# A change to a kernel

A Trainium2 kernel in raw Bass. Each change is traced through the code before it is run; then its result is given, and at the end why.

## The inputs

From the reference program:

~~~python
kernel_name = 'mk_gps_d4_gnn_r16_1f8160'
~~~

The reference program's inputs, by name, type and shape:

~~~text
x: float32 [3125, 256]
src: int32 [50000]
dst: int32 [50000]
edge_weight: float32 [50000]
L0_gnn_W: float32 [256, 256]
L0_gnn_att_src: float32 [4, 64]
L0_gnn_att_dst: float32 [4, 64]
L0_gnn_bias: float32 [256]
L0_gnn_gamma: float32 [256]
L0_gnn_beta: float32 [256]
L0_mix_w_qkv: float32 [256, 768]
L0_mix_b_qkv: float32 [768]
L0_mix_kln_g: float32 [32]
L0_mix_kln_b: float32 [32]
L0_mix_vln_g: float32 [32]
L0_mix_vln_b: float32 [32]
L0_mix_w1: float32 [256, 256]
L0_mix_b1: float32 [256]
L0_mix_w2: float32 [256, 256]
L0_mix_b2: float32 [256]
L0_ffn_gate_w: float32 [256, 8]
L0_ffn_gate_b: float32 [8]
L0_ffn_W1: float32 [8, 256, 512]
L0_ffn_b1: float32 [8, 512]
L0_ffn_W2: float32 [8, 512, 256]
L0_ffn_b2: float32 [8, 256]
L1_gnn_c1_w1: float32 [256, 256]
L1_gnn_c1_b1: float32 [256]
L1_gnn_c1_w2: float32 [256, 256]
L1_gnn_c1_b2: float32 [256]
L1_gnn_c1_g: float32 [256]
L1_gnn_c1_b: float32 [256]
L1_gnn_bn1_g: float32 [256]
L1_gnn_bn1_b: float32 [256]
L1_gnn_c2_w1: float32 [256, 256]
L1_gnn_c2_b1: float32 [256]
L1_gnn_c2_w2: float32 [256, 256]
L1_gnn_c2_b2: float32 [256]
L1_gnn_c2_g: float32 [256]
L1_gnn_c2_b: float32 [256]
L1_gnn_bn2_g: float32 [256]
L1_gnn_bn2_b: float32 [256]
L1_mix_W_qkv: float32 [256, 384]
L1_mix_W_out: float32 [128, 256]
L1_mix_b_out: float32 [256]
L1_ffn_Wg: float32 [256, 8]
L1_ffn_bg: float32 [8]
L1_ffn_bias: float32 [8]
L1_ffn_W1: float32 [8, 256, 512]
L1_ffn_b1: float32 [8, 512]
L1_ffn_W2: float32 [8, 512, 256]
L1_ffn_b2: float32 [8, 256]
L2_gnn_W: float32 [256, 256]
L2_gnn_att_src: float32 [8, 32]
L2_gnn_att_dst: float32 [8, 32]
L2_gnn_bias: float32 [256]
L2_gnn_gamma: float32 [256]
L2_gnn_beta: float32 [256]
L2_mix_W_qkv: float32 [256, 768]
L2_mix_b_qkv: float32 [768]
L2_mix_W_out: float32 [256, 256]
L2_mix_b_out: float32 [256]
L2_ffn_attention_mask: float32 [8, 1, 1, 256]
L2_ffn_wr: float32 [256, 1]
L2_ffn_br: float32 [1]
L2_ffn_w1: float32 [256, 1024]
L2_ffn_b1: float32 [1024]
L2_ffn_w2: float32 [1024, 256]
L2_ffn_b2: float32 [256]
L3_gnn_W1: float32 [256, 512]
L3_gnn_b1: float32 [512]
L3_gnn_W2: float32 [512, 512]
L3_gnn_b2: float32 [512]
L3_gnn_W3: float32 [512, 256]
L3_gnn_b3: float32 [256]
L3_mix_wq: float32 [256, 256]
L3_mix_wk: float32 [256, 256]
L3_mix_wv: float32 [256, 256]
L3_mix_wo: float32 [256, 256]
L3_mix_bo: float32 [256]
L3_mix_ln_k_g: float32 [64]
L3_mix_ln_k_b: float32 [64]
L3_mix_ln_v_g: float32 [64]
L3_mix_ln_v_b: float32 [64]
L3_ffn_Wr: float32 [256, 8]
L3_ffn_br: float32 [8]
L3_ffn_ln_g: float32 [8, 256]
L3_ffn_ln_b: float32 [8, 256]
L3_ffn_W1: float32 [8, 256, 1024]
L3_ffn_b1: float32 [8, 1024]
L3_ffn_W2: float32 [8, 1024, 256]
L3_ffn_b2: float32 [8, 256]
~~~

## The kernel

This version passes the check below. Parts that the changes do not touch are left out, as marked.

~~~python
import numpy as np
import concourse.bass as bass
from concourse import mybir
from contextlib import ExitStack
F32 = mybir.dt.float32
BF16 = mybir.dt.bfloat16
U16 = mybir.dt.uint16
I32 = mybir.dt.int32
ALU = mybir.AluOpType
ACT = mybir.ActivationFunctionType
AX = mybir.AxisListType.X
N, D, E = 3125, 256, 50000
P, T = 125, 25
# ... lines 14 to 26 left out
    def put(self, name, *key, by=1):
        v = self.value[name] = self.value.get(name, 0) + by
        assert v < 32000, name
        if key:
            self.steps[key] = (name, v)
        return self.sem(name), by
    def land(self, name, *key):
        return self.put(name, *key, by=16)
    def of(self, *key):
        name, v = self.steps.get(key, ("none", 1))
        return self.sem(name), v
    def last(self, name):
        return self.sem(name), self.value[name]
class Banks:
    def __init__(self, aps):
        self.aps, self.where = aps, {}
# ... lines 43 to 47 left out
    def take(self, *key, lo=0, hi=8):
        self.n += 1
        i = lo + self.n % (hi - lo)
        before, self.held[i], self.where[key] = self.held[i], key, i
        return self.aps[i], before
    def of(self, *key):
        return self.aps[self.where.get(key, 0)]
class Count:
# ... lines 56 to 59 left out
    memset = iota = affine_select = dma_start = indirect_dma_start = drain = wait_ge = then_inc = __call__
    def value_load(self, *a, **k):
        return 0
def bcast(v, n, k=1):
    s = list(v.shape)
    return v.unsqueeze(k).broadcast_to(s[:k] + [n] + s[k:])
def rows(v, n):
    return v.rearrange("(t p) f -> p t f", p=n)
def program(nc, inp, out):
    ctx = ExitStack()
    book = Book(lambda name: ctx.enter_context(nc.semaphore(name)))
    put, land, of, last = book.put, book.land, book.of, book.last
    arena = ctx.enter_context(nc.sbuf_tensor("arena", [128, WORDS], F32))
    banks = Banks([ctx.enter_context(nc.psum_tensor(f"bank{i}", [128, 512], F32)) for i in range(8)])
    def at(off, *dims, p=P, dt=F32):
        n = int(np.prod(dims))
        words = n if dt in (F32, I32) else (n + 1) // 2
        assert off + words <= WORDS, (off, words)
        v = arena[0:p, off:off + words]
        if dt != F32:
            v = v.bitcast(dt)
            v = v[:, 0:n]
        if len(dims) == 2:
            v = v.rearrange("p (a b) -> p a b", a=dims[0])
        elif len(dims) == 3:
            v = v.rearrange("p (a b c) -> p a b c", a=dims[0], b=dims[1])
        return v
    def dd(name, shape, dt=F32):
        return nc.dram_tensor(name, shape, dt, kind="Internal").ap()
    def vec_n(name):
        src = inp[name] if len(inp[name].shape) == 1 else inp[name].rearrange("a b -> (a b)")
# ... lines 91 to 102 left out
    X = at(X0, T, D)
    XN = at(XN0, T, D)
    XT = at(S0, 2, N, p=128)
    ident = at(K0, 128, p=128)
# ... lines 107 to 116 left out
    PV = SM + 250
    SLOTS, NT = 256, 32
    upper = at(PV, P)
# ... lines 120 to 123 left out
    MAGIC = 12582912.0
    XNT, SUM = dd("XNT", [N + 256, D]), dd("SUM", [N + 256, D])
    ROW = dd("ROW", [T, P])
    zeros, nowhere = at(PV + 367, 128, p=128), at(PV + 495, 1, p=128)
    def consts_pool(e):
        e.memset(zeros, 0.0).then_inc(*put("const"))
        e.memset(ident, 0.0).then_inc(*put("const"))
        e.memset(ones, 1.0).then_inc(*put("const"))
        e.memset(upper, 1.0).then_inc(*put("const"))
# ... lines 133 to 135 left out
        e.affine_select(out=ident, in_=ident, compare_op=ALU.not_equal, fill=1.0, base=0, pattern=[[-1, 128]],
                        channel_multiplier=1).then_inc(*put("const"))
        e.affine_select(out=tri, in_=ones[0:P, 0:P], compare_op=ALU.is_gt, fill=0.0, base=0, pattern=[[-1, P]],
                        channel_multiplier=1).then_inc(*put("const"))
        e.affine_select(out=upper, in_=upper, compare_op=ALU.is_gt, fill=0.0, base=0, pattern=[[1, P]],
                        channel_multiplier=-1).then_inc(*put("const"))
        for m, c in ((bmask32, 32), (bmask64, 64)):
            v = m.rearrange("p (b c) -> p b c", c=c)
            e.affine_select(out=v, in_=v, compare_op=ALU.is_ge, fill=0.0, base=0, pattern=[[-c, 128 // c], [0, c]],
                            channel_multiplier=1).then_inc(*put("const"))
            e.wait_ge(*last("const"))
            e.affine_select(out=v, in_=v, compare_op=ALU.is_ge, fill=0.0, base=c - 1,
                            pattern=[[c, 128 // c], [0, c]], channel_multiplier=-1).then_inc(*put("const"))
        for e8 in range(8):
            e.memset(iota8[:, e8:e8 + 1], float(8 - e8)).then_inc(*put("const"))
        e.iota(iota128.bitcast(I32), pattern=[[1, 128]], base=0, channel_multiplier=0).then_inc(*put("const"))
        e.iota(nowhere.bitcast(I32), pattern=[[1, 1]], base=N + 1, channel_multiplier=1).then_inc(*put("const"))
        e.iota(place1.bitcast(I32), pattern=[[1, 1]], base=1, channel_multiplier=1).then_inc(*put("const"))
        e.iota(kti, pattern=[[1, NT]], base=0, channel_multiplier=0).then_inc(*put("const", "consts"))
    def consts_dve(e):
        e.wait_ge(*of("consts"))
        e.tensor_copy(iota128, iota128.bitcast(I32)).then_inc(*put("const_v"))
        e.tensor_copy(nowhere, nowhere.bitcast(I32)).then_inc(*put("const_v"))
        e.tensor_copy(place1, place1.bitcast(I32)).then_inc(*put("const_v"))
# ... lines 160 to 168 stand in the diff
                *land("clear", "clear"))
        e.wait_ge(*of("clear"))
    HALVES = ((0, 13), (13, 25))
    def norm_tiles_dve(e, g, src, dst, by=None):
        for i, (t0, t1) in enumerate(HALVES):
            for t in range(t0, t1):
                if by:
                    e.wait_ge(*of(*by(t)))
                ins = e.bn_stats(st6[:, t, :], src[:, t, :])
# ... lines 178 to 189 left out
            for t in range(t0, t1):
                if t % 2 == 0:
                    e.tensor_scalar(dst[:, t, :], src[:, t, :], mv[:, t, 0:1], rs[:, t:t + 1], ALU.subtract,
                                    ALU.mult).then_inc(*put("norm_v", g, "tile", t))
    def norm_tiles_act(e, g, src, dst):
        for i, (t0, t1) in enumerate(HALVES):
# ... lines 196 to 198 left out
            for t in range(t0, t1):
                if t % 2:
                    e.activation(dst[:, t, :], src[:, t, :], ACT.Identity, bias=rs2[:, t:t + 1],
                                 scale=rs[:, t:t + 1]).then_inc(*put("norm_s", g, "tile", t))
    def turn_pe(e, g, src, ready):
# ... lines 204 to 214 left out
    def turn_dve(e, g, dst):
        for c, (n0, w) in enumerate(CH):
            e.wait_ge(*of(g, "turn", c, 0))
            e.tensor_copy(dst[:, 0, n0:n0 + w], banks.of(g, "turned", c, 0)[:, 0:w]).then_inc(
                *put("turn_v", g, "turned", c, 0))
    def turn_act(e, g, dst):
        for c, (n0, w) in enumerate(CH):
            e.wait_ge(*of(g, "turn", c, 1))
            e.activation(dst[:, 1, n0:n0 + w], banks.of(g, "turned", c, 1)[:, 0:w], ACT.Copy).then_inc(
# ... lines 224 to 232 left out
    def lin_n_pe(e, g, srcT, k, W, f, tiles, f0=0, bias=None, sem="lin_p"):
# ... lines 234 to 244 left out
    def add_x_dve(e, g, t, sem):
        e.wait_ge(*of(g, "mm", t))
        e.tensor_tensor(X[:, t, :], banks.of(g, "out", t)[0:P, 0:D], X[:, t, :], ALU.add).then_inc(
# ... lines 248 to 269 left out
    def heads_dve(e, g, heads, tmp, bias=None):
# ... lines 271 to 282 left out
        def centre(u):
# ... lines 284 to 289 left out
            e.tensor_reduce(s1, vv, AX, ALU.add).then_inc(*put("heads_v"))
# ... lines 291 to 293 left out
            e.tensor_tensor(vv, vv, bcast(s1, c, 2), ALU.subtract).then_inc(*put("heads_v", g, "centred", u))
        def spread(u):
            v, vv, tt, tv, s1, s2, s3, gg, bb = unit_of(u, heads, tmp)
            e.wait_ge(*of(g, "squared", u))
            e.tensor_reduce(s2, tv, AX, ALU.add).then_inc(*put("heads_v", g, "summed", u))
            e.wait_ge(*last("heads_v"))
            e.tensor_scalar(s2, s2, 1.0 / c, 1e-5, ALU.mult, ALU.add).then_inc(*put("heads_v", g, "spread", u))
        def scale(u):
# ... lines 302 to 305 left out
            e.tensor_tensor(vv, vv, bcast(s3, c, 2), ALU.mult).then_inc(*put("heads_v"))
            e.wait_ge(*last("heads_v"))
            e.tensor_tensor(vv, vv, bcast(gg, n), ALU.mult).then_inc(*put("heads_v"))
            e.wait_ge(*last("heads_v"))
            e.tensor_tensor(vv, vv, bcast(bb, n), ALU.add).then_inc(*put("heads_v", g, "headed", u))
# ... lines 311 to 321 left out
    def heads_act(e, g, heads, tmp, bias=False):
        def make(t0):
            for k in range(2):
                for t in range(t0, min(T, t0 + 5)):
                    if t % 2 and not bias:
                        e.wait_ge(*of(g + "kv"[k], "mm", t))
                        e.activation((kN, vN)[k][:, t, :], banks.of(g + "kv"[k], "out", t)[0:P, 0:D],
                                     ACT.Copy).then_inc(*put("heads_s", g + "kv"[k], "out", t))
# ... lines 330 to 349 left out
        for t0 in range(0, T, 5):
# ... lines 351 to 389 left out
    def queries_act(e, g, ci, bq=None):
        n0, w = CH[ci]
        for oo in range(2):
# ... lines 393 to 399 left out
            else:
                ins = e.activation(qc[ci % 2][:, oo, 0:w], banks.of(g, "q", ci, oo)[:, 0:w], ACT.Identity,
                                   bias=bq[:, oo:oo + 1])
# ... lines 403 to 409 left out
    def l0_mix_sp(e):
        for i, name in enumerate(("wq0", "wk0", "wv0")):
            e.dma_start(mixW[i], mat(inp[name])).then_inc(*land("mix_w"))
# ... lines 413 to 447 left out
    def l0_mix_act(e):
        g = "m0"
        heads_act(e, g, 8, XN, bias=True)
        for ci, (n0, w) in enumerate(CH):
            queries_act(e, g, ci, m0bq)
            for oo in range(2):
# ... lines 454 to 456 left out
                e.activation(m0hc[ci % 2][:, oo, 0:w], banks.of(g, "h", ci, oo)[:, 0:w], ACT.Gelu,
                             bias=m0b1[:, oo:oo + 1]).then_inc(*put("mix_s", g, "h", ci, oo))
# ... lines 459 to 552 left out
        ps, before = banks.take(g, "ctx")
# ... lines 554 to 658 left out
    def l2_mix_pe(e):
# ... lines 660 to 681 left out
        ps, before = banks.take(g, "norms")
# ... lines 683 to 687 left out
        for ci, (n0, w) in enumerate(CH):
# ... lines 689 to 693 left out
            for oo in range(2):
# ... lines 695 to 697 left out
                for kk in range(4):
                    lhs = (m2kv[:, kk, oo * 128:(oo + 1) * 128] if kk < 2
# ... lines 700 to 714 left out
    def l2_mix_act(e):
        g = "m2"
        def take(x, dst):
            for t in range(T):
                if t % 2:
                    e.wait_ge(*of(g + x, "mm", t))
                    if x == "v":
                        e.wait_ge(*of(g, "turn", len(CH) - 1, 1))
                    e.activation(dst[:, t, :], banks.of(g + x, "out", t)[0:P, 0:D], ACT.Copy).then_inc(
                        *put("mix_s", g + x, "out", t))
# ... lines 725 to 746 left out
        for ci, (n0, w) in enumerate(CH):
            i = ci % 2
            for oo in range(2):
# ... lines 750 to 752 left out
                e.activation(m2vc[i][:, oo, 0:w], banks.of(g, "at", ci, oo)[:, 0:w], ACT.Identity,
                             bias=m2bvt[:, oo:oo + 1]).then_inc(*put("mix_s", g, "at", ci, oo))
# ... lines 755 to 758 left out
        def take(x, dst, f):
            for t in range(T):
                if t % 2 == 0:
                    e.wait_ge(*of(g + x, "mm", t))
                    if x == "v" and t == 0:
                        e.wait_ge(*of(g, "turn", len(CH) - 1, 1))
                    e.tensor_tensor(dst[:, t, :], banks.of(g + x, "out", t)[0:P, 0:D], m2b[:, f:f + D],
                                    ALU.add).then_inc(*put("mix_v", g + x, "out", t))
# ... lines 767 to 825 left out
    def settle(e, ins, sem, *key):
        ins.then_inc(*put(sem, *key))
        e.wait_ge(*last(sem))
# ... lines 829 to 880 left out
        for t0 in range(0, T, 5):
# ... lines 882 to 901 left out
        for i, t0 in enumerate(range(0, T, 5)):
# ... lines 903 to 931 left out
        ps, before = banks.take(g, "logits")
# ... lines 933 to 941 left out
        for key, lhs in (("R", upper), ("TO", ones[0:P, 0:P])):
# ... lines 943 to 947 left out
        ps, before = banks.take(g, "rows_")
# ... lines 949 to 996 left out
    def moe_act(e, m):
# ... lines 998 to 1002 left out
        for k in range(NT):
            b1 = m.W[k % 3][:, 2 * m.hid + m.hp * D:2 * m.hid + m.hp * D + m.hp]
            for oo in range(m.hp):
# ... lines 1006 to 1008 left out
                e.activation(m.H[k % 2][:, oo, :], banks.of(g, "h", k, oo)[:, 0:SLOTS], m.fn,
                             bias=b1[:, oo:oo + 1]).then_inc(*put("moe_a", g, "h", k, oo))
    def moe_top2(e, m, V):
        src = V
        for r in range(2):
            dst, top = ((m.sel, m.m1), (m.o1, m.x1))[r]
# ... lines 1015 to 1019 left out
            if r == 0:
                settle(e, e.scalar_tensor_tensor(out=m.V2, in0=m.sel, scalar=-3e38, in1=V, op0=ALU.mult, op1=ALU.add),
                       "moe_v")
                src = m.V2
        settle(e, e.tensor_tensor(m.V2, m.sel, m.o1, ALU.add), "moe_v", m.g, "picked")
    def moe_dve(e, m):
# ... lines 1026 to 1028 left out
        ps = banks.of(g, "logits")[0:P, 0:200].rearrange("p (t e) -> p t e", e=8)
# ... lines 1030 to 1070 left out
        settle(e, e.scalar_tensor_tensor(out=m.R, in0=bcast(m.st, T), scalar=float(SLOTS), in1=m.R, op0=ALU.mult,
                                         op1=ALU.add), "moe_v")
# ... lines 1073 to 1079 left out
        settle(e, e.scalar_tensor_tensor(out=m.slo, in0=m.shi, scalar=-128.0, in1=m.sl, op0=ALU.mult, op1=ALU.add), "moe_v")
        shi, slo, wi = (v.rearrange("p i t -> p (i t)") for v in (m.shi, m.slo, m.wi))
        e.wait_ge(*of(g, "table"))
        e.tensor_tensor(m.lo1, bcast(iota128[0:P, :], 2 * T), bcast(slo, 128, 2), ALU.is_equal).then_inc(*put("moe_v"))
        e.tensor_tensor(m.hi1, bcast(iota128[0:P, 0:64], 2 * T), bcast(shi, 64, 2), ALU.is_equal).then_inc(*put("moe_v"))
# ... lines 1085 to 1095 left out
        ps = banks.of(g, "rows_")
        e.wait_ge(*of(g, "partmm", 1))
        e.tensor_scalar(m.rno, ps[:, 0:64], 1.0, None, ALU.subtract).then_inc(*put("moe_v"))
        e.wait_ge(*last("moe_v"))
        settle(e, e.scalar_tensor_tensor(out=m.rid, in0=ps[:, 64:128], scalar=float(P), in1=m.rno, op0=ALU.mult, op1=ALU.add),
               "moe_v")
# ... lines 1102 to 1107 left out
        for i in range(3):
            e.tensor_tensor(m.part1[i], m.hi1, bcast(m.wb[i].rearrange("p i t -> p (i t)"), 64, 2), ALU.mult).then_inc(
# ... lines 1110 to 1145 left out
        for i, t0 in enumerate(range(0, T, 5)):
# ... lines 1147 to 1159 left out
    def l2_ffn_sp(e):
# ... lines 1161 to 1163 left out
        vec_t(e, f2b1, inp["L2_ffn_b1"]).then_inc(*land("half_w"))
        e.dma_start(f2b2, vec_n("L2_ffn_b2")).then_inc(*land("half_w"))
        e.dma_start(f2W1, mat(inp["L2_ffn_w1"])).then_inc(*land("half_w"))
        e.dma_start(f2W2, mat(inp["L2_ffn_w2"])).then_inc(*land("half_w", "f2", "loads"))
# ... lines 1168 to 1170 left out
        e.dma_start(f2row, row_of(0, 0, N).partition_broadcast(P)).then_inc(*land("row", "f2", "row"))
    def l2_ffn_pe(e):
        g = "f2"
        ps, before = banks.take(g, "w")
# ... lines 1175 to 1182 left out
        ps, before = banks.take(g, "wT")
# ... lines 1184 to 1186 left out
        e.transpose(ps[0:T, 0:P], f2wN, ident[0:P, 0:P]).then_inc(*put("half_p", g, "wTmm"))
# ... lines 1188 to 1208 left out
    def l2_ffn_act(e):
        g = "f2"
        for ci, (n0, w) in enumerate(CH):
            for oo in range(8):
# ... lines 1213 to 1215 left out
                e.activation(f2H[ci % 2][:, oo, 0:w], banks.of(g, "h", ci, oo)[:, 0:w], ACT.Gelu_apprx_tanh,
                             bias=f2b1[:, oo:oo + 1]).then_inc(*put("half_s", g, "h", ci, oo))
    def l2_ffn_dve(e):
# ... lines 1219 to 1225 left out
        e.tensor_tensor(X, X, XN, ALU.add).then_inc(*put("half_v"))
        e.wait_ge(*of(g, "row"))
        n = 0
        for ci, (n0, w) in enumerate(CH):
            t0, t1 = n0 // P, (n0 + w) // P
            for t in range(t0, t1):
                sc, lo, hi = f2wN[:, t:t + 1], t * P, (t + 1) * P
                e.wait_ge(*last("half_v"))
                if t:
                    e.tensor_scalar(f2jk[:, 0:lo], f2row[:, 0:lo], sc, None, ALU.is_ge, ALU.add,
                                    accum_out=f2r[:, 0, t:t + 1]).then_inc(*put("half_v"))
                e.wait_ge(*last("half_v"))
                e.tensor_scalar(f2jk[:, lo:N], f2row[:, lo:N], sc, None, ALU.is_gt, ALU.add,
                                accum_out=f2r[:, 1, t:t + 1]).then_inc(*put("half_v"))
                e.wait_ge(*last("half_v"))
                e.scalar_tensor_tensor(out=f2jk[:, lo:hi], in0=f2row[:, lo:hi], scalar=sc, in1=tri, op0=ALU.is_equal,
# ... lines 1242 to 1248 left out
            for t in range(t0, t1):
                y = f2Y[n % 2]
                n += 1
                e.wait_ge(*of(g, "ymm", t))
                settle(e, e.tensor_tensor(y, banks.of(g, "y", t)[0:P, 0:D], f2b2, ALU.add), "half_v", g, "y", t)
                e.scalar_tensor_tensor(out=X[:, t, :], in0=y, scalar=f2cf[:, t:t + 1], in1=X[:, t, :], op0=ALU.mult,
                                       op1=ALU.add).then_inc(*put("half_v", g, "x", "done", t))
# ... lines 1256 to 1262 stand in the diff
    sRf, sRb = at(Q0 + 2496, 512, p=ROWS), at(Q0 + 3008, 512, p=ROWS)
    sB = [at(Q0 + 3520 + ROWS * i, ROWS, p=8) for i in range(4)]
    ncnt, nempty, ndinv = at(Q0 + 3936, T), at(Q0 + 3961, T), at(Q0 + 3986, T)
    J128 = at(Q0 + 4011, 128, p=128)
# ... lines 1267 to 1300 stand in the diff
        e.affine_select(out=J128, in_=J128, compare_op=ALU.not_equal, fill=1.0, base=-127, pattern=[[1, 128]],
                        channel_multiplier=1).then_inc(*put("prep_g", "p", "J"))
        for b in range(NB):
            if b % PB == 0:
                e.wait_ge(*of("p", "address", b // PB))
                if b == 0:
                    e.wait_ge(*of("p", "padded"))
            if b > 7:
                e.wait_ge(*of("p", "moved", b - 8))
            e.indirect_dma_start(out=REC[:, :], out_offset=bass.IndirectOffsetOnAxis(ap=ADR[:, b:b + 1], axis=0),
# ... lines 1311 to 1335 stand in the diff
            ps, before = banks.take("p", ("lrow", "trow")[i])
            if before:
                e.wait_ge(*of(*before))
            for q in range(4):
                ins = e.transpose(ps[0:100, q * 125:(q + 1) * 125], src[:, q * 100:(q + 1) * 100], ident[0:P, 0:P])
            ins.then_inc(*put("prep_p", "p", "rowmm", i))
        e.wait_ge(*of("p", "st"))
        for c in range(NB // 20):
# ... lines 1344 to 1347 left out
            for j in range(20):
                ins = e.matmul(ps[0:P, j * T:(j + 1) * T], pSL[c % 2][:, j, :], pST[:, c * 20 + j, :], start=True, stop=True)
            ins.then_inc(*put("prep_p", "p", "histmm", c))
        e.wait_ge(*of("p", "count"))
        for key, lhs in (("tot", ones[0:P, :]), ("up", upper)):
            ps, before = banks.take("p", key)
# ... lines 1354 to 1398 stand in the diff
            e.activation(pROW[i].rearrange("p q c -> p (q c)"), banks.of("p", key)[0:100, 0:500], ACT.Copy).then_inc(
                *put("prep_s", "p", key))
        for c in range(NB // 20):
            e.wait_ge(*of("p", "histmm", c))
            if c == 0:
                e.wait_ge(*of("p", "hb"))
            e.activation(pHB[:, :, 1 + c * 20:21 + c * 20], banks.of("p", "hist", c)[0:P, 0:500].rearrange(
# ... lines 1406 to 1418 stand in the diff
            settle(e, e.tensor_copy(v, v.bitcast(I32)), "prep_v")
# ... lines 1420 to 1443 stand in the diff
                e.wait_ge(*of("p", "histmm", c - 2))
            elif c == 0:
                e.wait_ge(*of("p", "padded"))
            e.tensor_tensor(pSL[c % 2], bcast(iotaL[0:P, :], 20), bcast(pL[:, c * 20:(c + 1) * 20], P, 2),
                            ALU.is_equal).then_inc(*put("prep_v", "p", "sl", c))
        e.wait_ge(*of("p", "hist", NB // 20 - 1))
        settle(e, e.tensor_reduce(ncnt, pHB[:, :, 1:NB + 1], AX, ALU.add), "prep_v", "p", "count")
        e.tensor_scalar(nempty, ncnt, 0.0, None, ALU.is_equal).then_inc(*put("prep_v"))
        e.tensor_scalar(ndinv, ncnt, 1.0, None, ALU.add).then_inc(*put("prep_v", "p", "deg"))
# ... lines 1453 to 1455 left out
        settle(e, e.tensor_scalar(pNCH, pNCH, MAGIC, None, ALU.add), "prep_v")
        settle(e, e.tensor_scalar(pNCH, pNCH, MAGIC, None, ALU.subtract), "prep_v")
        settle(e, e.tensor_tensor_scan(pCS, ones[:, 0:T], pNCH, 0.0, ALU.mult, ALU.add), "prep_v")
        e.wait_ge(*of("p", "upmm"))
        settle(e, e.tensor_copy(pUP[0:P, :], banks.of("p", "up")[0:P, 0:T]), "prep_v", "p", "up")
        settle(e, e.tensor_tensor(pTOT, pCS, pNCH, ALU.subtract), "prep_v")
        settle(e, e.scalar_tensor_tensor(out=pBASE[0:P, :], in0=pTOT[0:P, :], scalar=128.0, in1=pUP[0:P, :], op0=ALU.mult,
                                         op1=ALU.add), "prep_v")
# ... lines 1464 to 1502 stand in the diff
        settle(e, e.tensor_scalar(etid, pSLOT_K, pCS[:, 0:1], None, ALU.is_ge), "prep_v")
        for t in range(1, T - 1):
            settle(e, e.scalar_tensor_tensor(out=etid, in0=pSLOT_K, scalar=pCS[:, t:t + 1], in1=etid, op0=ALU.is_ge,
                                             op1=ALU.add), "prep_v")
        settle(e, e.tensor_scalar(eTK, etid[0:T, :], iotaP[0:T, :], None, ALU.is_equal), "prep_v", "p", "tiles")
    r0 = XN0
    rREC = at(r0, KC, 6, p=128)
    rDST, rPREV, rNEXT = (at(r0 + 2496 + 512 * i, 512, p=ROWS) for i in range(3))
    rROW = [at(r0 + 4032 + 256 * i, 512, p=ROWS, dt=BF16) for i in range(3)]
    rNEb = at(r0 + 4800, KC, p=128)
# ... lines 1513 to 1519 stand in the diff
        e.dma_start(DSTR[:, 512 * ROWS + 1:512 * ROWS + 2], rEDGE[:, 1:2]).then_inc(*land("order_e"))
        e.wait_ge(*of("o", "row", 3))
        e.dma_start(DSTR[:, 1:512 * ROWS + 1].rearrange("o (r j) -> (o r) j", j=512), rDST).then_inc(
            *land("order_e", "o", "dst"))
        e.wait_ge(*of("o", "dst"))
# ... lines 1525 to 1527 left out
        for i, dst in enumerate((SLR, STR, DLR)):
            e.wait_ge(*of("o", "row", i))
            e.dma_start(dst, rROW[i]).then_inc(*land("order_r", "o", "rows"))
        e.wait_ge(*of("o", "rows"))
        e.wait_ge(*of("o", "near"))
    def order_pe(e):
        e.wait_ge(*of("o", "rec"))
        v = rREC.rearrange("p (r g) c -> p g r c", g=4)
        for i, c in enumerate((3, 4, 1, 5)):
# ... lines 1537 to 1539 left out
            for g in range(4):
                ins = e.transpose(ps[0:ROWS, g * 128:(g + 1) * 128], v[:, g, :, c], ident[:, :])
            ins.then_inc(*put("order_p", "o", "rowmm", i))
        for i, (key, src) in enumerate((("first", rPREV), ("neb", rNEXT))):
# ... lines 1544 to 1547 left out
            for g in range(4):
                ins = e.transpose(ps[:, g * ROWS:(g + 1) * ROWS], src[:, g * 128:(g + 1) * 128], ident[0:ROWS, 0:ROWS])
            ins.then_inc(*put("order_p", "o", key + "mm"))
        ps, before = banks.take("o", "rb")
# ... lines 1552 to 1559 left out
        ps, before = banks.take("o", "ends2")
# ... lines 1561 to 1566 left out
    def order_act(e):
        for i in range(3):
            e.wait_ge(*of("o", "rowmm", i))
            e.activation(rROW[i], banks.of("o", "row", i)[0:ROWS, :], ACT.Copy).then_inc(*put("order_s", "o", "row", i))
    def order_dve(e):
# ... lines 1572 to 1574 left out
        e.tensor_copy(eidx, rREC[:, :, 0]).then_inc(*put("order_v"))
        e.tensor_copy(edl, rREC[:, :, 1]).then_inc(*put("order_v"))
        e.tensor_copy(ew, rREC[:, :, 2]).then_inc(*put("order_v"))
# ... lines 1578 to 1585 left out
        for key, dst in (("first", efirst), ("neb", rNEb)):
# ... lines 1587 to 1591 left out
        for i, src in enumerate((sRf, sRb)):
            e.tensor_copy(rB[2 * i], src[:, 0:1].broadcast_to([ROWS, 8])).then_inc(*put("order_v"))
# ... lines 1594 to 1614 left out
    def pass_begin_dve(e, m):
        e.memset(m.acc, 0.0).then_inc(*put("pass_v"))
        e.tensor_scalar(etidi, etid, float(m.full), None, ALU.mult).then_inc(*put("pass_v"))
# ... lines 1618 to 1626 left out
    def pass_pe(e, m):
        for k in range(KC):
# ... lines 1629 to 1631 left out
            e.wait_ge(*of(m.g, "onehot", k))
# ... lines 1633 to 1635 left out
            else:
                e.wait_ge(*of(m.g, "rows", k))
            e.matmul(ps[0:P, 0:m.full], m.S[k % SRING], m.G[k % RING], start=True, stop=True).then_inc(
                *put("pass_p", m.g, "summed", k))
    def pass_act(e, m):
        for k in range(KC):
            if k >= RING:
                e.wait_ge(*of(m.g, "summed", k - RING))
            e.activation(m.G[k % RING][:, m.width:m.full], m.extra[:, k, :], ACT.Copy).then_inc(
                *put("pass_s", m.g, "extra", k))
    def pass_dve(e, m):
        offs = []
        def onehot(k):
            if k < KC:
# ... lines 1650 to 1656 left out
                ins.then_inc(*put("pass_v", m.g, "onehot", k))
        def weigh(k):
            c = m.width // m.heads
            v = m.G[k % RING][:, 0:m.width].rearrange("p (h c) -> p h c", c=c)
            e.wait_ge(*of(m.g, "rows", k))
            e.tensor_tensor(v, v, bcast(m.factor[:, k, :], c, 2), ALU.mult).then_inc(*put("pass_v", m.g, "weighed", k))
# ... lines 1663 to 1718 left out
    def source_sp(e, a):
        e.dma_start(a.W, mat(inp[a.pre + "_W"])).then_inc(*land("gat_w"))
# ... lines 1721 to 1723 left out
        for t0 in range(0, T, 5):
            e.wait_ge(*of(a.g, "out", t0 + 4))
            e.wait_ge(*of(a.g, "out", t0 + 3))
            e.dma_start(rows(a.table, P)[:, t0:t0 + 5, :], a.h1[:, t0:t0 + 5].rearrange("p t h c -> p t (h c)")).then_inc(
# ... lines 1728 to 1732 left out
    def source_act(e, a):
        for t in range(T):
            if t % 2:
                e.wait_ge(*of(a.g, "mm", t))
                e.activation(a.h1[:, t, :, 0:a.C], banks.of(a.g, "out", t)[0:P, 0:D].rearrange("p (h c) -> p h c", c=a.C),
                             ACT.Copy).then_inc(*put("gat_s", a.g, "out", t))
# ... lines 1739 to 1750 left out
        for att, dst in zip(a.att, (a.asN, a.adN)):
# ... lines 1752 to 1757 left out
        settle(e, e.scalar_tensor_tensor(out=a.slN, in0=a.slN, scalar=0.2, in1=a.slN, op0=ALU.mult, op1=ALU.max), "gat_v")
    def logits_sp(e, a):
        for i in range(KC // 16):
            for j, src in enumerate((SLR, DLR, STR)):
                if i > 1:
                    e.wait_ge(*of(a.g, "looked", i - 2))
                e.dma_start(a.pieces[i % 2][j], src.rearrange("r j -> (r j)")[i * 2048:(i + 1) * 2048].partition_broadcast(
                    (P, P, T)[j])).then_inc(*land("logit_p%d" % (i % 2), a.g, "piece", i))
    def logits_pe(e, a):
# ... lines 1767 to 1769 left out
        for q in range(6 * H // 6):
# ... lines 1771 to 1774 left out
            for u in range(6):
                j, s = (6 * q + u) // 3, u % 3
                src = (a.hi, a.mid, a.lo)[s][1 + j // H][:, j % H, :]
# ... lines 1778 to 1825 left out
        for i, src in enumerate((a.asN, a.adN, a.slN)):
# ... lines 1827 to 1868 left out
        settle(e, e.scalar_tensor_tensor(out=a.as_, in0=a.as_, scalar=0.2, in1=a.as_, op0=ALU.mult, op1=ALU.max), "logit_v")
# ... lines 1870 to 1931 left out
    def largest_dve(e, a):
# ... lines 1933 to 1940 left out
        for i in range(2):
# ... lines 1942 to 1957 left out
            src = banks.of(a.g, "in", 2 if i else 0)[0:ROWS, 0:H]
# ... lines 1959 to 1994 left out
        settle(e, e.scalar_tensor_tensor(out=den, in0=v[:, :, :, C], scalar=a.eps, in1=exs, op0=ALU.add, op1=ALU.add),
               "join_v")
# ... lines 1997 to 2013 left out
        for t0 in range(0, T, 5):
# ... lines 2015 to 2038 left out
        for t0 in range(0, T, 5):
# ... lines 2040 to 2057 left out
    def conv_pe(e, g, src, wa, wb, bias, ready=None):
# ... lines 2059 to 2061 left out
        lin_n_pe(e, g, src, 2, wa, D, range(T), bias=bias[0:1, :], sem="conv_p")
# ... lines 2063 to 2098 left out
    def conv_act(e, g, bb):
# ... lines 2100 to 2103 left out
        for ci, (n0, w) in enumerate(CH):
# ... lines 2105 to 2109 left out
            for oo in range(2):
                e.wait_ge(*of(g, "secondmm", ci, oo))
                e.activation(c1h2[:, oo, n0:n0 + w], banks.of(g, "second", ci, oo)[:, 0:w], ACT.Identity,
                             bias=bb[:, oo:oo + 1]).then_inc(*put("conv_s", g, "second", ci, oo))
# ... lines 2114 to 2245 left out
    def l3_gnn_act(e):
        for ci, (n0, w) in enumerate(CH):
# ... lines 2248 to 2252 left out
            for oo in range(4):
                e.wait_ge(*of("d3a", "tmm", ci, oo))
                e.activation(d3hT[:, oo, n0:n0 + w], banks.of("d3a", "t", ci, oo)[:, 0:w], ACT.Tanh,
                             bias=d3b1[:, oo:oo + 1]).then_inc(*put("deg_s", "d3a", "t", ci, oo))
        scaled_act(e, "d3c", d3acc2, 512)
        for ci, (n0, w) in enumerate(CH):
            for kk in range(4):
                e.wait_ge(*of("d3c", "turn", ci, kk))
                e.activation(d3hT[:, kk, n0:n0 + w], banks.of("d3c", "h", ci, kk)[:, 0:w], ACT.Tanh,
                             bias=d3b2[:, kk:kk + 1]).then_inc(*put("deg_s", "d3c", "h", ci, kk))
        scaled_act(e, "d3e", d3acc, D)
    def l3_gnn_dve(e):
# ... lines 2265 to 2292 left out
        for t0 in range(0, T, 5):
            e.tensor_tensor(X[:, t0:t0 + 5, :], X[:, t0:t0 + 5, :], bcast(d3b3, 5), ALU.add).then_inc(*put("deg_v"))
# ... lines 2295 to 2482 left out
    def gpsimd_program(e):
# ... lines 2484 to 2503 left out
        r = rest(e, r + 1)
        r = rest(e, r + 1)
        r = rest(e, r + 1)
        r = rest(e, r + 1)
        l3_gnn_pool(e)
# ... lines 2509 to 2515 stand in the diff
        fence(e, 1)
        l0_mix_sp(e)
        fence(e, 2)
        fence(e, 3)
        source_sp(e, gats[0])
# ... lines 2521 to 2552 left out
        for t0 in range(0, T, 5):
            e.wait_ge(*of("f3", "x", "done", t0 + 4))
            e.dma_start(rows(out, P)[:, t0:t0 + 5, :], X[:, t0:t0 + 5, :]).then_inc(*land("out"))
        e.wait_ge(*last("out"))
    count = Count()
    for step in (tensor_program, scalar_program, vector_program, gpsimd_program, sync_program):
# ... lines 2559 to 2595 left out
        elif name in _DERIVED:
# ... lines 2597 to 2608 left out
def kernel(**inputs):
# ... lines 2610 to 2613 left out
    aps = {n: nc.dram_tensor(n, a.shape, mybir.dt.from_np(a.dtype), kind="ExternalInput").ap()
# ... lines 2615 to 2619 left out
~~~

## The check

Each version is built for the chip and then run in the instruction-level simulator with its race detector on. The run must end, and the outputs must be finite and agree with the reference within bounds. A version can fail by a data race, a semaphore race, a deadlock, NaN or inf, wrong values, a read of memory that it has not written, or a refusal by the build. The simulator fills memory that was never written with NaN and refuses most reads of bytes that still belong to an earlier tile.

## Change 1, to the kernel above

~~~diff
--- before.py
+++ after.py
@@ -160,9 +160,6 @@
         e.tensor_copy(kj, kti).then_inc(*put("const_v"))
         e.wait_ge(*last("const_v"))
         e.tensor_scalar(kslots, kj[:, 0:T], float(SLOTS), None, ALU.mult).then_inc(*put("const_v"))
-    def consts_sp(e):
-        e.dma_start(X, rows(inp["x"], P)).then_inc(*land("x", "x"))
-        e.wait_ge(*of("x"))
     def clear_sp(e):
         for v in (XNT, SUM):
             e.dma_start(v[N:N + 256, :].rearrange("(a b) (c d) -> a (b c) d", b=2, d=128), bcast(zeros, 4)).then_inc(
@@ -1256,7 +1253,6 @@
     KC = 416
     NB, PB = 400, 40
     ROWS = KC // 4
-    HUGE = 3221225472.0
     eidx, edl, ew = at(Q0, KC, p=128, dt=I32), at(Q0 + 416, KC, p=128), at(Q0 + 832, KC, p=128)
     etid, etidi = at(Q0 + 1248, KC, p=128), at(Q0 + 1664, KC, p=128, dt=I32)
     efirst = at(Q0 + 2080, KC, p=128)
@@ -1267,34 +1263,34 @@
     eTK = at(Q0 + 4139, KC, p=T, dt=BF16)
     iotaL, iotaP = at(Q0 + 4347, P, p=128), at(Q0 + 4472, 1, p=128)
     J104 = J128[0:ROWS, 128 - ROWS:128]
-    VAL = at(42000, NB, 6)
-    ADR = at(44400, NB, dt=I32)
+    VAL = at(42000, NB, 6, p=128)
+    ADR = at(44400, NB, p=128, dt=I32)
     p0 = XN0
     pSI, pDI = at(p0, NB, dt=I32), at(p0 + 400, NB, dt=I32)
     pT, pL, pW = at(p0 + 800, NB), at(p0 + 1200, NB), at(p0 + 1600, NB)
-    pONE = at(p0 + 2000, 1, dt=BF16)
-    pSLOT, pC1, pC2 = (at(p0 + 2400 + 400 * i, NB) for i in range(3))
-    pSLOT_K = at(p0 + 2800, KC, p=128)
+    pSLOT, pC1 = at(p0 + 2500, NB), at(p0 + 2900, NB)
+    pSLOT_K = at(p0 + 2500, KC, p=128)
     pCS, pNCH, pTOT, pUP, pBASE = (at(p0 + 3600 + 32 * i, T, p=128) for i in range(5))
-    pJK = [at(41300 + 250 * i, 4, 125, dt=BF16) for i in range(2)]
-    pNT, pIDB = at(p0 + 3928, 125, dt=BF16), at(p0 + 3992, 126, dt=BF16)
+    pONE = at(p0 + 3928, 1, dt=BF16)
     pROW = [at(p0 + 4056 + 250 * i, 4, 125, p=100, dt=BF16) for i in range(2)]
-    pTMP = at(p0 + 4600, 5, NB)
-    pSEL = at(p0 + 4600, 20, T)
+    pSEL = [at(p0 + 4600 + 1000 * i, 20, 2 * T) for i in range(2)]
     pST = at(p0 + 6600, NB, T, dt=BF16)
-    pHI, pLO = at(p0 + 11600, NB, T, dt=BF16), at(p0 + 16600, NB, T, dt=BF16)
+    pX = [at(p0 + 11600 + 3500 * i, PB, 2 * T + P, dt=BF16) for i in range(2)]
+    pLR = at(p0 + 18600, PB, P, dt=BF16)
     pHB = at(p0 + 21600, T, NB + 1)
     pSL = [at(p0 + 31640 + 1250 * i, 20, P, dt=BF16) for i in range(2)]
-    pLR = [at(p0 + 21600 + 5000 * i, PB, P, dt=BF16) for i in range(2)]
-    pTR = [at(p0 + 24100 + 5000 * i, PB, P, p=T, dt=BF16) for i in range(2)]
+    pTR = [at(p0 + 31640 - 31640 * i, PB, P, p=T, dt=BF16) for i in range(2)]
     pPAD = at(p0 + 31640, KC, 6, p=128)
-    REC = dd("REC", [128 * KC, 6])
+    pJK = [at(41300 + 125 * i, 2, P, dt=BF16) for i in range(4)]
+    SPARE = 128 - P
+    REC = dd("REC", [128 * KC + SPARE * NB, 6])
     LROW, TROW = dd("LROW", [NB, P], BF16), dd("TROW", [NB, P], BF16)
     SLR, STR, DLR = (dd(n, [ROWS, 512], BF16) for n in ("SLR", "STR", "DLR"))
     DSTR = dd("DSTR", [1, 512 * ROWS + 2])
     def prep_pool(e):
         e.iota(iotaL.bitcast(I32), pattern=[[1, P]], base=0, channel_multiplier=0).then_inc(*put("prep_g"))
         e.iota(iotaP.bitcast(I32), pattern=[[1, 1]], base=0, channel_multiplier=1).then_inc(*put("prep_g"))
+        e.iota(ADR, pattern=[[SPARE, NB]], base=128 * KC - P, channel_multiplier=1).then_inc(*put("prep_g"))
         e.iota(etidi, pattern=[[1, KC]], base=0, channel_multiplier=0).then_inc(*put("prep_g", "p", "iotas"))
         e.memset(J128, 0.0).then_inc(*put("prep_g"))
         e.wait_ge(*last("prep_g"))
@@ -1311,25 +1307,30 @@
                                  in_=VAL[:, b, :], in_offset=None).then_inc(*land("sort%d" % (b % 8), "p", "moved", b))
         for i in range(8):
             e.wait_ge(*of("p", "moved", NB - 1 - i))
-    def prep_sp(e):
-        e.dma_start(pDI, inp["dst"].rearrange("(p b) -> p b", b=NB)).then_inc(*land("edges"))
+    def edges_sp(e):
+        e.dma_start(pDI, inp["dst"].rearrange("(p b) -> p b", b=NB)).then_inc(*land("edges", "p", "targets"))
         e.dma_start(pSI, inp["src"].rearrange("(p b) -> p b", b=NB)).then_inc(*land("edges"))
         e.dma_start(pW, inp["edge_weight"].rearrange("(p b) -> p b", b=NB)).then_inc(
             *land("edges", "p", "edges"))
+        e.dma_start(X, rows(inp["x"], P)).then_inc(*land("x", "x"))
+    def prep_sp(e):
         e.wait_ge(*of("p", "pad"))
-        e.dma_start(REC.rearrange("(p k) c -> p (k c)", p=128), pPAD.rearrange("p k c -> p (k c)")).then_inc(
+        e.dma_start(REC[0:128 * KC, :].rearrange("(p k) c -> p (k c)", p=128), pPAD.rearrange("p k c -> p (k c)")).then_inc(
             *land("prep_pad", "p", "padded"))
         for i, (dst, key) in enumerate(((LROW, "lrow"), (TROW, "trow"))):
             e.wait_ge(*of("p", key))
             e.dma_start(dst.rearrange("(q r) c -> r q c", r=100), pROW[i]).then_inc(*land("prep_rows", "p", "rows"))
         e.wait_ge(*of("p", "rows"))
-        e.wait_ge(*of("p", "split"))
+        e.wait_ge(*of("p", "count"))
         for i in range(NB // PB):
+            if i:
+                e.wait_ge(*of("p", "onehot", i - 1))
             if i > 1:
-                e.wait_ge(*of("p", "pairsmm", 10 * i - 11))
-            e.dma_start(pLR[i % 2], LROW[i * PB:(i + 1) * PB, :].partition_broadcast(P)).then_inc(*land("prep_b%d" % (i % 2)))
+                e.wait_ge(*of("p", "pairsmm", 20 * i - 21))
+            e.dma_start(pLR, LROW[i * PB:(i + 1) * PB, :].partition_broadcast(P)).then_inc(*land("prep_b"))
             e.dma_start(pTR[i % 2], TROW[i * PB:(i + 1) * PB, :].partition_broadcast(T)).then_inc(
-                *land("prep_b%d" % (i % 2), "p", "piece", i))
+                *land("prep_b", "p", "piece", i))
+        e.wait_ge(*of("x"))
     def prep_pe(e):
         e.wait_ge(*of("p", "tl"))
         for i, src in enumerate((pL, pT)):
@@ -1354,45 +1355,31 @@
             if before:
                 e.wait_ge(*of(*before))
             e.matmul(ps[0:lhs.shape[1], 0:T], lhs, ncnt, start=True, stop=True).then_inc(*put("prep_p", "p", key + "mm"))
-        e.wait_ge(*of("p", "split"))
         def ranks(n):
-            i, r = n // 10, n % 10
+            i, r = n // 20, n % 20
+            if r == 0 and i > 1:
+                e.wait_ge(*of("p", "rank", i - 2))
+            e.wait_ge(*of("p", "pairs", n))
+            for j in range(2):
+                ins = e.matmul(banks.aps[6 + i % 2][0:P, r * 2 + j:r * 2 + j + 1], pJK[n % 4][:, j, :], pONE, start=True,
+                               stop=True)
+            ins.then_inc(*put("prep_p", "p", "rankmm", n))
+        for n in range(NB // 2):
+            i, r = n // 20, n % 20
             if r == 0:
-                ps, before = banks.take("p", "rank", i, lo=6, hi=8)
-                if before:
-                    e.wait_ge(*of(*before))
-            ps = banks.of("p", "rank", i)
-            e.wait_ge(*of("p", "pairs", n))
-            for j in range(4):
-                ins = e.matmul(ps[0:P, r * 4 + j:r * 4 + j + 1], pJK[n % 2][:, j, :], pONE, start=True, stop=True)
-            ins.then_inc(*put("prep_p", "p", "rankmm", n))
-        for n in range(NB // 4):
-            i, c, q = n // 10, n % 10 // 5, n % 5
-            if n % 10 == 0:
-                e.wait_ge(*of("p", "onehot", i))
-            if q == 0:
-                ps, before = banks.take("p", "sel", 2 * i + c, hi=6)
-                if before:
-                    e.wait_ge(*of(*before))
-                for j in range(20):
-                    b = i * PB + c * 20 + j
-                    lhs = pLR[i % 2][:, c * 20 + j, :]
-                    e.matmul(ps[0:P, j * T:(j + 1) * T], lhs, pHI[:, b, :], start=True, stop=False)
-                    ins = e.matmul(ps[0:P, j * T:(j + 1) * T], lhs, pLO[:, b, :], start=False, stop=True)
-                ins.then_inc(*put("prep_p", "p", "selmm", 2 * i + c))
-            ps, before = banks.take("p", "pairs", n, hi=6)
-            if before:
-                e.wait_ge(*of(*before))
-            for j in range(4):
-                o = c * 20 + q * 4 + j
-                out_ = ps[0:P, j * 125:(j + 1) * 125]
-                e.matmul(out_, pLR[i % 2][:, o, :], pLR[i % 2][:, o, :], start=True, stop=False)
-                e.matmul(out_, pTR[i % 2][:, o, :], pTR[i % 2][:, o, :], start=False, stop=False)
-                ins = e.matmul(out_, pIDB[:, 0:P], pNT, start=False, stop=True)
+                e.wait_ge(*of("p", "lo", i))
+            if n > 5:
+                e.wait_ge(*of("p", "picked", n - 6))
+            for j in range(2):
+                x, o = pX[i % 2][:, 2 * r + j, :], 175 * j
+                e.matmul(banks.aps[n % 6][0:P, o:o + 175], x[:, 2 * T:], x, start=True, stop=False)
+                ins = e.matmul(banks.aps[n % 6][0:P, o + 50:o + 175], pTR[i % 2][:, 2 * r + j, :], pTR[i % 2][:, 2 * r + j, :],
+                               start=False, stop=True)
             ins.then_inc(*put("prep_p", "p", "pairsmm", n))
-            if n:
-                ranks(n - 1)
-        ranks(NB // 4 - 1)
+            if n > 1:
+                ranks(n - 2)
+        ranks(NB // 2 - 2)
+        ranks(NB // 2 - 1)
     def prep_act(e):
         for i, key in enumerate(("lrow", "trow")):
             e.wait_ge(*of("p", "rowmm", i))
@@ -1406,13 +1393,24 @@
                 "p (j t) -> p t j", t=T), ACT.Copy).then_inc(*put("prep_s", "p", "hist", c))
         e.wait_ge(*of("p", "deg"))
         e.activation(ndinv, ndinv, ACT.Sqrt).then_inc(*put("prep_s", "p", "root"))
-        e.wait_ge(*of("p", "minus"))
-        for n in range(NB // 4):
-            e.wait_ge(*of("p", "pairsmm", n))
-            if n > 1:
-                e.wait_ge(*of("p", "rankmm", n - 2))
-            e.activation(pJK[n % 2].rearrange("p j c -> p (j c)"), banks.of("p", "pairs", n)[0:P, 0:500], ACT.Relu,
-                         bias=pC2[:, 0:1]).then_inc(*put("prep_s", "p", "pairs", n))
+        def high(i):
+            if i < NB // PB:
+                if i > 1:
+                    e.wait_ge(*of("p", "pairsmm", 20 * i - 21))
+                e.activation(pX[i % 2][:, :, 0:T].rearrange("p b t -> p t b"), pHB[:, :, i * PB:(i + 1) * PB], ACT.Copy
+                             ).then_inc(*put("prep_s", "p", "hi", i))
+        e.wait_ge(*of("p", "bases"))
+        high(0)
+        for n in range(NB // 2):
+            i, r = n // 20, n % 20
+            if r == 2:
+                high(i + 1)
+            e.wait_ge(*of("p", "pairs", n))
+            if n > 19 and r % 10 == 0:
+                e.wait_ge(*of("p", "chosen", n // 10 - 2))
+            e.activation(pSEL[n // 10 % 2][:, 2 * (n % 10):2 * (n % 10) + 2, :],
+                         banks.aps[n % 6][0:P, 0:350].rearrange("p (j c) -> p j c", c=175)[:, :, 0:2 * T], ACT.Copy
+                         ).then_inc(*put("prep_s", "p", "picked", n))
     def prep_dve(e):
         for v in (iotaL, iotaP):
             e.wait_ge(*of("p", "iotas"))
@@ -1420,24 +1418,23 @@
         e.tensor_copy(etid, etidi).then_inc(*put("prep_v"))
         e.memset(pHB[:, :, 0], 0.0).then_inc(*put("prep_v", "p", "hb"))
         e.memset(pPAD, 0.0).then_inc(*put("prep_v"))
-        e.tensor_copy(pIDB[:, 0:P], ident[0:P, 0:P]).then_inc(*put("prep_v"))
+        e.memset(VAL, 0.0).then_inc(*put("prep_v"))
         e.memset(pONE, 1.0).then_inc(*put("prep_v"))
-        e.tensor_scalar(pNT, upper, 1.0, None, ALU.subtract).then_inc(*put("prep_v"))
         e.wait_ge(*last("prep_v"))
         e.memset(pPAD[:, :, 1], -1.0).then_inc(*put("prep_v"))
         e.memset(pPAD[:, :, 5], -1.0).then_inc(*put("prep_v", "p", "pad"))
         e.wait_ge(*of("p", "edges"))
-        e.tensor_copy(VAL[:, :, 5], pDI).then_inc(*put("prep_v"))
-        e.tensor_copy(VAL[:, :, 2], pW).then_inc(*put("prep_v"))
-        settle(e, e.tensor_copy(VAL[:, :, 0], pSI), "prep_v")
-        for val, t, l in ((VAL[:, :, 5], pT, pL), (VAL[:, :, 0], VAL[:, :, 4], VAL[:, :, 3])):
-            settle(e, e.tensor_scalar(t, val, 125.0, None, ALU.is_ge), "prep_v")
-            for j in range(2, T):
-                settle(e, e.scalar_tensor_tensor(out=t, in0=val, scalar=125.0 * j, in1=t, op0=ALU.is_ge, op1=ALU.add),
-                       "prep_v")
+        for c, src in ((5, pDI), (2, pW), (0, pSI)):
+            ins = e.tensor_copy(VAL[0:P, :, c], src)
+            ins.then_inc(*put("prep_v"))
+        e.wait_ge(*last("prep_v"))
+        for val, t, l in ((VAL[0:P, :, 5], pT, pL), (VAL[0:P, :, 0], VAL[0:P, :, 4], VAL[0:P, :, 3])):
+            settle(e, e.tensor_scalar(t, val, 0.008, -0.496, ALU.mult, ALU.add), "prep_v")
+            settle(e, e.tensor_scalar(t, t, MAGIC, None, ALU.add), "prep_v")
+            settle(e, e.tensor_scalar(t, t, MAGIC, None, ALU.subtract), "prep_v")
             settle(e, e.scalar_tensor_tensor(out=l, in0=t, scalar=-125.0, in1=val, op0=ALU.mult, op1=ALU.add), "prep_v",
                    "p", "tl" if t is pT else "sltl")
-        e.tensor_copy(VAL[:, :, 1], pL).then_inc(*put("prep_v"))
+        e.tensor_copy(VAL[0:P, :, 1], pL).then_inc(*put("prep_v"))
         e.tensor_tensor(pST, bcast(iotaL[0:P, 0:T], NB), bcast(pT, T, 2), ALU.is_equal).then_inc(*put("prep_v", "p", "st"))
         for c in range(NB // 20):
             if c > 1:
@@ -1464,39 +1461,53 @@
         for t in range(T):
             ins = e.tensor_tensor_scan(pHB[:, t, 0:NB], ones[0:P, 0:1].broadcast_to([P, NB]), pHB[:, t, 0:NB],
                                        pBASE[0:P, t:t + 1], ALU.mult, ALU.add)
-        settle(e, ins, "prep_v")
-        for t0 in range(0, T, 5):
-            q = pHB[:, t0:t0 + 5, 0:NB]
-            hi, lo = (v[:, :, t0:t0 + 5].rearrange("p b t -> p t b") for v in (pHI, pLO))
-            settle(e, e.tensor_scalar(pTMP, q, HUGE, None, ALU.add), "prep_v")
-            settle(e, e.tensor_scalar(hi, pTMP, HUGE, None, ALU.subtract), "prep_v")
-            settle(e, e.tensor_tensor(lo, q, hi, ALU.subtract), "prep_v", "p", "split")
-        e.memset(pC2[:, 0:1], -1.0).then_inc(*put("prep_v", "p", "minus"))
-        def onehots(i):
+        settle(e, ins, "prep_v", "p", "bases")
+        def onehots(i, step):
             if i < NB // PB:
-                e.wait_ge(*of("p", "piece", i))
-                e.tensor_scalar(pLR[i % 2], pLR[i % 2], iotaP[0:P, :], None, ALU.is_equal).then_inc(*put("prep_v"))
-                e.tensor_scalar(pTR[i % 2], pTR[i % 2], iotaP[0:T, :], None, ALU.is_equal).then_inc(
-                    *put("prep_v", "p", "onehot", i))
-        onehots(0)
-        for i in range(NB // PB):
-            onehots(i + 1)
-            for c in range(2):
-                b0 = i * PB + c * 20
-                e.wait_ge(*of("p", "selmm", 2 * i + c))
-                settle(e, e.tensor_tensor(pSEL, banks.of("p", "sel", 2 * i + c)[0:P, 0:500].rearrange("p (j t) -> p j t", t=T),
-                                          pST[:, b0:b0 + 20, :], ALU.mult), "prep_v", "p", "sel", 2 * i + c)
-                settle(e, e.tensor_reduce(pSLOT[:, b0:b0 + 20], pSEL, AX, ALU.add), "prep_v")
-            bs = slice(i * PB, (i + 1) * PB)
-            s, c1 = pSLOT[:, bs], pC1[:, bs]
-            e.wait_ge(*of("p", "rankmm", 10 * i + 9))
-            settle(e, e.tensor_tensor(s, s, banks.of("p", "rank", i)[0:P, 0:PB], ALU.add), "prep_v", "p", "rank", i)
-            settle(e, e.tensor_scalar(c1, s, 1.0 / 128, -127.0 / 256, ALU.mult, ALU.add), "prep_v")
-            settle(e, e.tensor_scalar(c1, c1, MAGIC, None, ALU.add), "prep_v")
-            settle(e, e.tensor_scalar(c1, c1, MAGIC, None, ALU.subtract), "prep_v")
-            settle(e, e.scalar_tensor_tensor(out=s, in0=c1, scalar=-128.0, in1=s, op0=ALU.mult, op1=ALU.add), "prep_v")
-            settle(e, e.scalar_tensor_tensor(out=s, in0=s, scalar=float(KC), in1=c1, op0=ALU.mult, op1=ALU.add), "prep_v")
-            settle(e, e.tensor_copy(ADR[:, bs], s), "prep_v", "p", "address", i)
+                x = pX[i % 2]
+                if step == 0:
+                    e.wait_ge(*of("p", "piece", i))
+                    if i > 1:
+                        e.wait_ge(*of("p", "pairsmm", 20 * i - 21))
+                    e.tensor_scalar(x[:, :, 2 * T:], pLR, iotaP[0:P, :], None, ALU.is_equal).then_inc(
+                        *put("prep_v", "p", "onehot", i))
+                elif step == 1:
+                    e.tensor_scalar(pTR[i % 2], pTR[i % 2], iotaP[0:T, :], None, ALU.is_equal).then_inc(*put("prep_v"))
+                else:
+                    e.wait_ge(*of("p", "hi", i))
+                    e.tensor_tensor(x[:, :, T:2 * T].rearrange("p b t -> p t b"), pHB[:, :, i * PB:(i + 1) * PB],
+                                    x[:, :, 0:T].rearrange("p b t -> p t b"), ALU.subtract).then_inc(
+                        *put("prep_v", "p", "lo", i))
+        for step in range(3):
+            onehots(0, step)
+        for n in range(NB // 2):
+            i, r = n // 20, n % 20
+            if r in (4, 7, 12):
+                onehots(i + 1, (4, 7, 12).index(r))
+            e.wait_ge(*of("p", "pairsmm", n))
+            if n > 3:
+                e.wait_ge(*of("p", "rankmm", n - 4))
+            e.scalar_tensor_tensor(out=pJK[n % 4], in0=banks.aps[n % 6][0:P, 0:350].rearrange("p (j c) -> p j c", c=175)[
+                :, :, 2 * T:], scalar=2.0, in1=bcast(upper, 2), op0=ALU.is_ge, op1=ALU.mult).then_inc(
+                *put("prep_v", "p", "pairs", n))
+            if r % 10 == 9:
+                c = n // 10
+                sel = pSEL[c % 2].rearrange("p b (s t) -> p b s t", t=T)
+                e.wait_ge(*of("p", "picked", n))
+                settle(e, e.tensor_tensor(sel, sel, bcast(pST[:, c * 20:(c + 1) * 20, :], 2, 2), ALU.mult), "prep_v")
+                settle(e, e.tensor_reduce(pSLOT[:, c * 20:(c + 1) * 20], pSEL[c % 2], AX, ALU.add), "prep_v",
+                       "p", "chosen", c)
+            if r == 19:
+                bs = slice(i * PB, (i + 1) * PB)
+                s, c1 = pSLOT[:, bs], pC1[:, bs]
+                e.wait_ge(*of("p", "rankmm", n))
+                settle(e, e.tensor_tensor(s, s, banks.aps[6 + i % 2][0:P, 0:PB], ALU.add), "prep_v", "p", "rank", i)
+                settle(e, e.tensor_scalar(c1, s, 1.0 / 128, -127.0 / 256, ALU.mult, ALU.add), "prep_v")
+                settle(e, e.tensor_scalar(c1, c1, MAGIC, None, ALU.add), "prep_v")
+                settle(e, e.tensor_scalar(c1, c1, MAGIC, None, ALU.subtract), "prep_v")
+                settle(e, e.scalar_tensor_tensor(out=s, in0=c1, scalar=-128.0, in1=s, op0=ALU.mult, op1=ALU.add), "prep_v")
+                settle(e, e.scalar_tensor_tensor(out=s, in0=s, scalar=float(KC), in1=c1, op0=ALU.mult, op1=ALU.add), "prep_v")
+                settle(e, e.tensor_copy(ADR[0:P, bs], s), "prep_v", "p", "address", i)
         e.wait_ge(*of("p", "root"))
         e.reciprocal(ndinv, ndinv).then_inc(*put("prep_v"))
         settle(e, e.tensor_copy(pSLOT_K, etid), "prep_v")
@@ -1513,7 +1524,7 @@
     rB = [at(r0 + 5216 + 8 * i, 8, p=ROWS) for i in range(4)]
     rEDGE = at(r0 + 5256, 2, p=1)
     def order_sp(e):
-        e.dma_start(rREC.rearrange("p k c -> p (k c)"), REC.rearrange("(p k) c -> p (k c)", p=128)).then_inc(
+        e.dma_start(rREC.rearrange("p k c -> p (k c)"), REC[0:128 * KC, :].rearrange("(p k) c -> p (k c)", p=128)).then_inc(
             *land("order", "o", "rec"))
         e.wait_ge(*of("o", "edge"))
         e.dma_start(DSTR[:, 0:1], rEDGE[:, 0:1]).then_inc(*land("order_e"))
@@ -2509,7 +2520,7 @@
         r = rest(e, r + 1)
         moe_pool(e, moes[2])
     def sync_program(e):
-        consts_sp(e)
+        edges_sp(e)
         r = rest(e, 1)
         prep_sp(e)
         clear_sp(e)
~~~

### Trace

1. Hunks, in order.
 - `consts_sp` goes. Its X load moves to the end of `edges_sp`, and its wait moves to the end of `prep_sp`.
 - `HUGE` goes.
 - The layout changes: `VAL` and `ADR` get 128 partitions, `pX`, `pLR`, `pTR`, `pSEL`, `pJK` and `pONE` are laid anew, and `REC` grows by 3*400 rows.
 - `prep_pool` gains an iota on `ADR`.
 - `prep_sp` uses one semaphore, `prep_b`, and one `pLR`.
 - `prep_pe` uses banks n%6 and 6+i%2 directly, two blocks per trip, 200 trips.
 - `prep_act` does the high halves and copies to `pSEL`. `prep_dve` does the rounding division, the one-hots, the low halves, the compare and the ranks.
 - `order_sp` reads `REC[0:128*KC, :]`. `sync_program` calls `edges_sp`.

2. Layout, words from p0.
 - `pTR[1]` 0-2500; `pSLOT` 2500-2900; `pC1` 2900-3300; `pSLOT_K` 2500-2916; `pCS`..`pBASE` 3600-3753; `pONE` 3928.
 - `pROW` 4056-4556; `pSEL` 4600-6600 (20*50 words each); `pST` 6600-11600.
 - `pX` is 40*175 bf16 = 3500 words each, 11600-18600; `pLR` 18600-21100; `pHB` 21600-31625.
 - `pSL` 31640-34140, shared with `pTR[0]` and `pPAD`. In words of the arena, not from p0, `pJK` is 4*125 words, 41300-41800; `VAL` starts at 42000 and `ADR` at 44400.
 - The static overlaps are `pTR[1]` with pSI/pDI/pT/pL/pW, `pTR[0]` with `pSL`/`pPAD`, and `pSLOT_K` with `pSLOT`/`pC1`. Time must separate these.

3. Can `pTR[0]` land while `pSL` is read? SP waits for "count", whose reduce follows `e.wait_ge(*of("p", "hist", NB // 20 - 1))`. ACT's copy for that chunk waited on "histmm" 19, so the PE reads are over. The `pPAD` DMA was waited as "padded" before the first `pSL` write.

4. Can `pTR[1]` overwrite pT or pL too early? The readers are the transposes (SP waits for "rows", behind "lrow" and "trow"), the division steps, the `pST` compare, the `VAL` copies and the `pSL` compares. The DVE ones all precede "count" on prep_v. No reader of these bytes remains printed after it.

5. `pSLOT_K` is written by `settle(e, e.tensor_copy(pSLOT_K, etid), ...)` after the whole DVE loop, when every ADR value has been settled. It is the same engine, with settles between.

6. The moved X load and the early edge loads. `edges_sp` runs before `rest(e, 1)`. pDI, pSI and pW lie at XN0; the printed constant writers touch their own areas only. `land("edges", "p", "edges")` is the third DMA, so its wait is 48, which only all three reach. X is waited on at the end of `prep_sp`, before `fence(e, 1)`. The first norm would write XN, which holds the prep buffers, so it belongs after prep. The bodies of rest and fence are left out.

7. `ADR` and `REC`. The iota gives 53248-125+3b+p; partition 125 at b=0 gives 53248, and partition 127 at b=399 gives 53248+1197+2 = 54447, below 54448 rows. Addresses stay unique and in bounds. The iota on partitions 0-124 is overwritten by DVE after its wait on "iotas". Rows 125-127 of `VAL` are zeroed by `e.memset(VAL, 0.0)`, waited before the copies. The order phase reads only the first 53248 rows, so spares do no harm.

8. The new division: val*0.008-0.496 for val=125k+r gives k-0.496 to k+0.496. Adding MAGIC (ulp 1) rounds to k, with margin 0.004 against errors near 1e-6. k=0, r=0 gives -0.496, which rounds to 0. The result is right, with a settle after each step.

9. Halves. ACT writes pHB rounded to bf16 and DVE writes the difference. Slots stay under 53248, where the bf16 step is 256, so the remainder is at most 128 and is exact in bf16. One-hot matmuls pick each half, and the fp32 sum is exact.

10. Matmul algebra. lhsT = x[:, 50:175] is the one-hot of L, and rhs x gives columns 0-50 the two halves and 50-175 "same L"; the second matmul adds "same T". Does `start=True` for j=1 harm j=0? The Trainium skill's PSUM page says it clears the bank's bits, not its data. j=0 is already complete, and its columns 0-175 are not accumulated again. The second matmul finds the bits its own first one set. 350 columns fit 512. `is_ge` 2.0 times `upper` (column > partition), used as lhsT with `pONE`, counts earlier equals.

11. Banks 0-5, trip by trip. n=0: PE waits for "lo" 0, which is behind "bases", the last histogram read and the "up" copy on DVE; no older reader remains. n=6: PE waits for "picked" 0. Do DVE and ACT read one bank together? The skill's PSUM page says even two reads collide. ACT has `e.wait_ge(*of("p", "pairs", n))` before its copy, so ACT follows DVE, and "picked" n-6 covers both.

12. Banks 6 and 7. ranks(40) waits for "rank" 0, settled by DVE at n=19 after "rankmm" 19. All 40 columns r*2+j are written before the read of `[0:P, 0:PB]`. At n=199, the tail calls ranks(198) and ranks(199), which DVE awaits.

13. Old holders such as ("p", "hist", c) have steps that exist and are done. Are the direct users then unguarded? order_pe starts at "rec", a DMA of REC that can follow only the last scatter, hence address 9, "rank" 9, and every "picked" and "pairs". Its barrier is among the left-out lines.

14. Deadlock trial. DVE n=19 waits for rankmm 19, issued after pairsmm 21. pairsmm 20 needs "lo" 1, which DVE issued at r=12 of n=12, after "hi" 1, which ACT does at n=2. pairsmm 21 needs "picked" 15. No cycle. ACT n=20 needs "chosen" 0, done by DVE at n=9 after "picked" 9. DVE n=4 needs "piece" 1, which SP issues after "onehot" 0. DVE n=44 needs "piece" 3: SP waited on "onehot" 2 and pairsmm 39. All are earlier.

15. Rings. `pJK` slot n%4 waits for rankmm n-4. `pX[i%2]` waits for pairsmm 20i-21, the last trip of group i-2, in `high` and in step 0 (i=2 gives 19). `pLR` is reloaded after "onehot" i-1. `pTR[i%2]` is reloaded after pairsmm 20i-21, and PE's wait on "lo" counts past step 1 on prep_v. `prep_b` reaches 32(i+1) only with both loads of piece i, and the next pair starts after "onehot" i, so no foreign increment fills a wait.

16. Operands. The compare has one PSUM input and one SBUF input. `sel` is [125,20,2,25] against `bcast(pST..., 2, 2)`, the same shape. The reduce over 50 gives [125,20] in fp32. ACT's copy is [125,2,50] on both sides. GpSimd touches no PSUM.

17. Weighing: no printed line yields a failure. The riskiest access is the direct use of banks 0-7 outside `take`. It is closed by `e.wait_ge(*of("p", "lo", i))`, "picked" n-6, DVE's wait on "pairsmm" n, ACT's wait on "pairs" n and, for banks 6 and 7, "rank" i-2 and DVE's wait on "rankmm" n. What remains open is the left-out barriers and any removed name in a left-out line. A pass is expected.

Verdict before the run: it passes the check (chance of passing: 86 in 100).

### Result

The version passed the check. It also gave the right result on a Trainium2 chip.

## Why change 1 passed

A near version failed with a data race:

~~~text
PsumBankConflict: PSUM bank conflict (core 0): Activation READ(bank0) and the earlier DVE READ(bank0) both use PSUM bank 0, partitions 0-31, and nothing orders them: the earlier instruction is DVE instruction #86 and engine Activation is only synchronized with DVE instructions through #85.
[cut]
~~~

From that version to this one:

~~~diff
--- before.py
+++ after.py
@@ -1370,5 +1370,4 @@
                 e.wait_ge(*of("p", "lo", i))
             if n > 5:
-                e.wait_ge(*of("p", "pairs", n - 6))
                 e.wait_ge(*of("p", "picked", n - 6))
             for j in range(2):
@@ -1407,5 +1406,5 @@
             if r == 2:
                 high(i + 1)
-            e.wait_ge(*of("p", "pairsmm", n))
+            e.wait_ge(*of("p", "pairs", n))
             if n > 19 and r % 10 == 0:
                 e.wait_ge(*of("p", "chosen", n // 10 - 2))
~~~

The riskiest place is the six-bank ring. Both engines read one result bank: DVE's compare takes `banks.aps[n % 6][0:P, 0:350]`, columns `2 * T:`, and ACT copies columns `0:2 * T` of the same bank. Disjoint columns do not help. The rule, from the Trainium skill's PSUM page and the message alike, is that two engines may not access one bank × quadrant at once, even when both only read.

ACT's `e.wait_ge(*of("p", "pairs", n))` puts its copy after DVE's compare. `"pairs", n` also implies `"pairsmm", n`, so the matmul is covered. The PE then needs only `e.wait_ge(*of("p", "picked", n - 6))` before reusing the bank: a finished ACT copy implies a finished DVE read.

In the near version ACT waited on `"pairsmm", n`, so both readers were released together. The PE's extra wait on `"pairs", n - 6` ordered only its later write, not the readers. The message says just that: an Activation read and a DVE read of bank 0, with Activation synchronized through DVE #85 and the read at #86. It names neither line; the pair is likely the compare and the copy at an `n` divisible by 6. The version given also ran right on a chip; the near version on a chip is not run.

The trace in hindsight. Step 11 decided it: it asked whether DVE and ACT read one bank together and closed this with ACT's wait on "pairs", adding that "picked" n-6 covers both earlier readers.

Recounted: `pX` 3500 words each, the last spare address 54447 of 54448 rows, `20 * i - 21` giving 19 at i=2 and 39 at i=3, and `ranks(19)` issued after pairsmm 21.

Step 6 (constants, rest and fence) and step 13 (the barrier before the order phase) rested partly on left-out lines. The pass settles those for the simulator, and the right chip output agrees with steps 8 and 9 on the rounding and the halves.

To carry over. When a change makes two engines read different columns of the same PSUM bank, check that one reader waits for the other and not only for the matmul, and that the bank's next writer waits for the last reader in that chain.
